# A change to a kernel

A Trainium2 kernel in raw Bass. Each change is traced through the code before it is run; then its result is given, and at the end why.

## The inputs

From the reference program:

~~~python
kernel_name = 'mk_adaln_d1_jaxref_r4_e0b12a'
_drawn_inputs = setup_inputs
def setup_inputs(seed: int=0):
    np.random.seed(seed)
    _w = jnp.asarray
    def _L0_attn_setup():
        import jax, jax.numpy as jnp
        import numpy as np
        key = jax.random.key(seed)
        k1, k2, k3 = jax.random.split(key, 3)
        N, S, D = (8, 512, 256)
        x = jax.random.normal(k1, (N, S, D), dtype=jnp.float32)
        std = np.sqrt(2.0 / D).astype(np.float32)
        w_lhs = jax.random.normal(k2, (1, 1, D), dtype=jnp.float32) * std
        w_rhs = jax.random.normal(k3, (1, 1, D), dtype=jnp.float32) * std
        return {'x': x, 'w_lhs': w_lhs, 'w_rhs': w_rhs}
    _L0_attn_in = _L0_attn_setup()
    def _L0_ffn_setup():
        import jax, jax.numpy as jnp
        import numpy as np
        HIDDEN = 256
        INTER = 1024
        key = jax.random.key(seed)
        k1, k2, k3, k4, k5 = jax.random.split(key, 5)
        hidden_states = jax.random.normal(k1, (4, 512, HIDDEN), dtype=jnp.float32)
        W1 = jax.random.normal(k2, (HIDDEN, INTER), dtype=jnp.float32) * (1.0 / np.sqrt(HIDDEN))
        b1 = jax.random.normal(k3, (INTER,), dtype=jnp.float32) * 0.02
        W2 = jax.random.normal(k4, (INTER, HIDDEN), dtype=jnp.float32) * (1.0 / np.sqrt(INTER))
        b2 = jax.random.normal(k5, (HIDDEN,), dtype=jnp.float32) * 0.02
        return {'hidden_states': hidden_states, 'W1': W1, 'b1': b1, 'W2': W2, 'b2': b2}
    _L0_ffn_in = _L0_ffn_setup()
    _L0_c = _w((lambda *s: np.random.randn(*s).astype(np.float32) * 0.05)(8, 256))
    _L0_wmod = _w((lambda *s: np.random.randn(*s).astype(np.float32) * 0.05)(256, 6 * 256) * 256 ** (-0.5))
    _d = {'L0_attn_x': _L0_attn_in['x'], 'L0_attn_w_lhs': _L0_attn_in['w_lhs'], 'L0_attn_w_rhs': _L0_attn_in['w_rhs'], 'L0_ffn_W1': _L0_ffn_in['W1'], 'L0_ffn_b1': _L0_ffn_in['b1'], 'L0_ffn_W2': _L0_ffn_in['W2'], 'L0_ffn_b2': _L0_ffn_in['b2'], 'L0_c': _L0_c, 'L0_wmod': _L0_wmod}
    _x0 = _d['L0_attn_x']
    _d['L0_attn_x'] = jax.random.normal(jax.random.fold_in(jax.random.key(seed), 1), (8, 1024, 256), dtype=_x0.dtype)
    del _x0
    return _d
def setup_inputs(seed=0):
    import zlib
    import numpy as np
    out = dict(_drawn_inputs(seed))
    spreads = {}
    factors = {'L0_attn_w_lhs': 8.0, 'L0_attn_w_rhs': 8.0, 'L0_ffn_b1': 8.0, 'L0_ffn_b2': 8.0}
    for name, (base, spread) in spreads.items():
        noise = np.random.default_rng([zlib.crc32(name.encode()), seed]).standard_normal(out[name].shape)
        drawn = base * np.exp(spread * noise) if base else spread * noise
        out[name] = jnp.asarray(drawn.astype(out[name].dtype))
    for name, factor in factors.items():
        out[name] = (out[name] * factor).astype(out[name].dtype)
    return out
~~~

## The kernel

This version passes the check below. Parts that the changes do not touch are left out, as marked.

~~~python
from contextlib import ExitStack
import concourse.bass as bass
from concourse import mybir
F32 = mybir.dt.float32
F32R = mybir.dt.float32r
ALU = mybir.AluOpType
ACT = mybir.ActivationFunctionType
AX = mybir.AxisListType
P = 128
EPS = 1e-5
BEFORE_STEPS = {
    "pe": """
        MA.0+ T0.0+ MF.1+ MF.0+ T0.1+ SA.0+
    """,
    "act": """
        MA.0+ T0.0+ T0.1+
    """,
    "dve": """
        L1.0+ SI.0+ N0.0+ L1.1+ T0.0+ N0.1+ T0.1+
    """,
    "pool": """
        L1.0+ N0.0+ L1.1+ N0.1+
    """,
    "sp": """
    """,
}
FIRST_STEPS = {
    "pe": """
        SC.0 MF.2 MF.3 SC.1 MD.0 SC.2 SC.3 SC.4 MB.0 SC.5 SC.6 SC.7 AV.0 MB.1 AV.1 AV.2 AV.3 AV.4 AV.5 AV.6
        TP.0 WR.0 AV.7
    """,
    "act": """
        WS.0 EU.0 EX.0 EU.1 EU.2 EX.1 EU.3 L1.0+ EX.2 TH.0+ EX.3 EX.4 EX.5 EX.6 TH.1+ MC.0 EX.7 T2.0
    """,
    "dve": """
        SC.0 MF.0 L1.0+ SC.1 GA.0 SC.2 BH.0+ SC.3 SC.4 SU.0 SU.1 SC.5 SU.2 SC.6 SC.7 SU.3 SB.0 SB.1 SB.2
        SB.3 L1.1+ AV.0 SB.4 SB.5 AV.1 BH.1+ AV.2 SB.6 AV.3 TH.0+ AV.4 SB.7 AV.5 XG.0 TH.1+ AV.6 AV.7 T2.0
        XG.1 VO.0
    """,
    "pool": """
        L1.0+ N1.0+ WS.0 XC.0 XC.1 L1.1+ XC.2 N1.1+ XC.3 L2.0 N2.0 L2.1
    """,
    "sp": """
        AM.0 GB.0 SH.0+ RH.0+ XT.1+ SH.1+ RH.1+ X0.0+
    """,
}
SECOND_STEPS = {
    "pe": """
# ... lines 49 to 71 left out
STEPS = {
# ... lines 73 to 96 left out
LAST_STEPS = {
# ... lines 98 to 110 left out
    """,
    "pool": """
        N2.1- F.0- F.1- XC.0 F.2- F.3- XC.1 F.4- F.5- F.6- XC.2 F.7- F.8- XC.3 F.9- F.10- F.11- L2.0 N2.0
        F.12- F.13- F.14- F.15- L2.1
    """,
    "sp": """
        AM.0 SW.0 SR.0 GA.0- S2.1- X1.0 SW.1 R2.1- SR.1 S2.0 GB.0 O0.0- R2.0 O1.0- O1.1-
    """,
}
AFTER_STEPS = {
    "pe": """
        F.0- F.1- F.2- F.3- F.4- F.5- G.0- G.1- G.2- G.3- G.4- F.6- G.5- F.7- F.8- G.6- F.9- G.7- F.10-
        F.11- G.8- F.12- F.13- G.9- G.10- F.14- G.11- G.12- F.15- G.13- G.14- G.15-
    """,
    "act": """
        F.0- F.1- F.2- F.3- F.4- F.5- T2.1- F.6- F.7- F.8- F.9- F.10- F.11- F.12- F.13- F.14- F.15-
    """,
    "dve": """
        B2.1- XG.2- XG.3- T2.1- OUT.0- OUT.1-
    """,
    "pool": """
        N2.1- F.0- F.1- F.2- F.3- F.4- F.5- F.6- F.7- F.8- F.9- F.10- F.11- F.12- F.13- F.14- F.15-
    """,
    "sp": """
        GA.0- S2.1- R2.1- O0.0- O1.0- O1.1-
    """,
}
class Phase:
    def __init__(self, orders, which, turn_base):
        suffixes = {"-": "prev", "+": "next"}
        self.steps = {}
        for engine, order in orders.items():
            self.steps[engine] = []
            for step in order.split():
                if suffixes.get(step[-1], "this") in which:
                    kind, number = step.rstrip("+-").split(".")
                    self.steps[engine].append((kind, int(number)))
        self.has = which
        self.turn_base = turn_base
        self.turns = [step for step in self.steps["dve"] if step[0] in ("TH", "T2")]
    def turn(self, b, kind, n):
        return self.turn_base(b) + self.turns.index((kind, n))
def phases(NB):
    made = {}
    def add(name, which, turn_base, steps):
        made[name] = Phase(steps, which, turn_base)
        return len(made[name].turns)
# ... lines 158 to 165 left out
def block_kernel(nc, x, w_lhs, w_rhs, W1, b1, W2, b2, cT, wmod, out):
    NB, ROWS, D = x.shape
    FF = W1.shape[1]
    T = ROWS // P
    DK = D // P
    FT = FF // P
    HR = ROWS // 2
    HT = T // 2
    QP = 32
    Q = P // QP
    RING = 3
    VW = D + 2
    assert T == 8 and DK == 2 and FT == 8 and HR == 512 and NB >= 4
    NF = 2 * FT
    first_col = [P * j for j in range(T)]
    first_col[3], first_col[7] = 2 * P, 6 * P
    PH = phases(NB)
    x_rows = x.rearrange("b (h t p) d -> b h p t d", p=P, h=2)
    out_rows = out.rearrange("b (h t p) d -> b h p t d", p=P, h=2)
    mod_rows = nc.dram_tensor("mod_rows", [NB, 4, D], F32, kind="Internal").ap()
    score_blocks = nc.dram_tensor("score_blocks", [2, P, Q * 2 * P], F32, kind="Internal").ap()
    block_rows = nc.dram_tensor("block_rows", [P, D * HT], F32, kind="Internal").ap()
    with ExitStack() as ctx:
        sb = lambda name, shape, dt=F32: ctx.enter_context(nc.sbuf_tensor(name, shape, dt))
        psum = lambda name, shape: ctx.enter_context(nc.psum_tensor(name, shape, F32))
        sem = lambda name: ctx.enter_context(nc.semaphore(name))
        ident = sb("ident", [P, P])
        W1hi, W1lo = sb("W1hi", [P, DK, FF], F32R), sb("W1lo", [P, DK, FF], F32R)
        W2hi, W2lo = sb("W2hi", [P, FT, D], F32R), sb("W2lo", [P, FT, D], F32R)
# ... lines 195 to 198 left out
        attn_mod, gb_b2, gb_all = sb("attn_mod", [P, 2, D]), sb("gb_b2", [P, D]), sb("gb_all", [P, D])
        S = sb("S", [P, T, ROWS])
        with nc.sbuf_tensor("W1_sb", [P, DK, FF], F32) as W1_sb, nc.sbuf_tensor("W2_sb", [P, FT, D], F32) as W2_sb:
            pass
        with nc.sbuf_tensor("stage", [P, 2, Q, HT, 2, QP], F32) as stage, nc.sbuf_tensor("between", [P, 2, T, P], F32), \
                nc.sbuf_tensor("lower", [P, 2, Q, HT, 2, QP], F32) as lower:
            pass
        Phi, Plo = sb("Phi", [P, RING, T, P], F32R), sb("Plo", [P, RING, T, P], F32R)
        with nc.sbuf_tensor("L_first", [P, DK, ROWS], F32) as L_first, nc.sbuf_tensor("R_first", [P, DK, ROWS], F32) as R_first:
# ... lines 208 to 210 left out
        with nc.sbuf_tensor("V_unsplit", [P, T, 2 * VW], F32) as V_unsplit:
            V_first = V_unsplit[:, :, VW:2 * VW]
        V = sb("V", [P, T, 2 * VW], F32R)
        x_cur = sb("x_cur", [P, T, D])
        x_mlp = sb("x_mlp", [P, T, D])
        ln_v, ln_t = sb("ln_v", [P, HT, D]), sb("ln_t", [P, HT, D])
# ... lines 217 to 220 left out
        hid = sb("hid", [P, 2, HR])
        hid_hi, hid_lo = sb("hid_hi", [P, RING, HR], F32R), sb("hid_lo", [P, RING, HR], F32R)
# ... lines 223 to 239 left out
        row_cols = hid[:, 0, 256:256 + NB * 4 * DK]
        by_batch = hid[0:NB * 4 * DK, 0, 384:384 + P]
        score = [psum("score0", [P, ROWS]), psum("score1", [P, ROWS])]
        col = [psum("col0", [P, HR]), psum("col1", [P, HR])]
        acc = psum("acc", [P, 2, 2, D])
        mod_a_ps = score[1][:, 0:2 * DK * NB]
        mod_b_ps = acc[:, 0, 0, 0:4 * DK * NB]
        by_batch_ps = acc[0:NB * 4 * DK, 1, 0, 0:P]
        max_ps = score[1]
        featT_ps = [[col[0][:], col[1][:]], [score[1][:, 0:HR], score[1][:, HR:ROWS]]]
        first_max = [col[0], col[1]]
        first_turn = [score[1][:, 0:HR], score[1][:, HR:ROWS]]
        av_ps = [score[0][:, 0:VW], score[0][:, HR:HR + VW]]
        c_in, scale_in, bias_in = sem("c_in"), sem("scale_in"), sem("bias_in")
        wmod_a_in, wmod_b_in, w_in = sem("wmod_a_in"), sem("wmod_b_in"), sem("w_in")
        mods_stored = sem("mods_stored")
        ln1_in = sem("ln1_in")
        x_in = [sem("x_in0"), sem("x_in1")]
        attn_mod_in, gb_b2_in, gb_in = sem("attn_mod_in"), sem("gb_b2_in"), sem("gb_in")
        stored = [sem("stored0"), sem("stored1")]
        passed = sem("passed")
        const_ready, pool_const = sem("const_ready"), sem("pool_const")
        silu_step, sig_step = sem("silu_step"), sem("sig_step")
        modT_mm, mod_mm, mod_step = sem("modT_mm"), sem("mod_mm"), sem("mod_step")
        row_cols_ready = sem("row_cols_ready")
        modT_ready, mods_ready = sem("modT_ready"), sem("mods_ready")
        w_hi_ready, w_ready = sem("w_hi_ready"), sem("w_ready")
        scores_done, scores_read = sem("scores_done"), sem("scores_read")
# ... lines 268 to 270 left out
        sub_upper, exp_upper = sem("sub_upper"), sem("exp_upper")
# ... lines 272 to 274 left out
        mod_l_ready, mod_r_ready = sem("mod_l_ready"), sem("mod_r_ready")
        av_done, av_read, inv_ready = sem("av_done"), sem("av_read"), sem("inv_ready")
        av_scaled, x2_stats, x2_mv = sem("av_scaled"), sem("x2_stats"), sem("x2_mv")
        xc_done, xg_done = sem("xc_done"), sem("xg_done")
        ln1_stats, ln1_mv, ln1_eps, ln1_rstd, ln1_done = sem("ln1_stats"), sem("ln1_mv"), sem("ln1_eps"), sem("ln1_rstd"), sem("ln1_done")
        ln2_eps, ln2_rstd, ln2_done = sem("ln2_eps"), sem("ln2_rstd"), sem("ln2_done")
        v_mean, v_ln, v_hi, v_done = sem("v_mean"), sem("v_ln"), sem("v_hi"), sem("v_done")
        col_done, col_read = sem("col_done"), sem("col_read")
        mod_a_ready, mod_b_ready = sem("mod_a_ready"), sem("mod_b_ready")
        feat_hi, feat_done = sem("feat_hi"), sem("feat_done")
        hid_hi_done, hid_lo_done = sem("hid_hi_done"), sem("hid_lo_done")
        acc_first_done, acc_done, acc_mul, out_done = sem("acc_first_done"), sem("acc_done"), sem("acc_mul"), sem("out_done")
        def wait(eng, semaphore, value):
            if not (isinstance(value, int) and value <= 0):
                eng.wait_ge(semaphore, value)
        def wait_apart(eng, semaphore, value):
            eng.wait_ge(semaphore, value)
            eng.sem_inc(passed, 1)
        def over_batches(eng, part):
            part(-1, PH["before"])
            part(0, PH["first"])
            part(1, PH["second"])
            with eng.Fori(2, NB - 1) as b:
                part(b, PH["middle"])
            part(NB - 1, PH["last"])
            part(NB, PH["after"])
        block = ctx.enter_context(nc.Block())
        @block.sync
        def _(sp):
# ... lines 304 to 320 left out
            def store_blocks(turn):
                sp.wait_ge(blocks_done, turn + 1)
                sp.dma_start(block_rows, blocks[:]).then_inc(blocks_stored, 16)
            def load_turned(turn, without_dma):
                sp.wait_ge(blocks_stored, 16 * (turn - without_dma) + 16)
                for q in range(Q):
                    cols = slice(q * DK * P, (q + 1) * DK * P)
                    sp.dma_start(blocks[q * QP:(q + 1) * QP, :].rearrange("a (i f) -> a i f", i=Q),
                                 block_rows[:, cols].rearrange("(i a) f -> a i f", a=QP)).then_inc(turned, 16)
            def part(b, ph):
                f = b - 1
                for kind, n in ph.steps["sp"]:
                    if kind == "AM":
                        if ph is PH["second"]:
                            sp.wait_ge(av_read, T)
                        else:
                            wait(sp, xc_done, T // 2 * b)
                        sp.dma_start(attn_mod[:].rearrange("p a d -> p (a d)"),
                                     mod_rows[b, 0:2, :].rearrange("a d -> (a d)").partition_broadcast(P)).then_inc(attn_mod_in, 16)
                    elif kind == "GA":
                        sp.dma_start(gb_all[:], mod_rows[f, 2, :].partition_broadcast(P)).then_inc(gb_in, 16)
                    elif kind == "GB":
                        sp.dma_start(gb_b2[:], mod_rows[b, 3, :].partition_broadcast(P)).then_inc(gb_b2_in, 16)
                    elif kind == "S2":
                        store_blocks(ph.turn(b, "T2", n))
                    elif kind == "R2":
                        load_turned(ph.turn(b, "T2", n), 0 if ph is PH["first"] else 1)
                    elif kind == "SH":
                        store_blocks(ph.turn(b, "TH", n))
                    elif kind == "RH":
                        load_turned(ph.turn(b, "TH", n), 0 if ph is PH["first"] else 1)
                    elif kind == "SW":
                        sp.wait_ge(stage_done, HT * (b - 1) + 2 * n + 2)
                        sp.dma_start(score_blocks[n], stage[:, n].rearrange("p u v t r -> p (u v t r)")).then_inc(stage_stored, 16)
                    elif kind == "SR":
                        sp.wait_ge(stage_stored, 16 * (2 * b + n - 1))
                        for u in range(Q):
                            sp.dma_start(lower[u * QP:(u + 1) * QP, n].rearrange("a u v t r -> a u (v t r)"),
                                         score_blocks[n][:, u * 2 * P:(u + 1) * 2 * P].rearrange("(u a) f -> a u f", a=QP)).then_inc(scores_turned, 16)
                    elif kind == "XT":
                        sp.wait_ge(blocks_done, ph.turn(b, "TH", 0) + 1 if n == 1 else ph.turn(b, "T2", 1) + 1)
                        sp.dma_start(ln_t[:], x_rows[b + 1, n]).then_inc(ln1_in, 16)
                    elif kind == "X1":
                        sp.wait_ge(xg_done, T // 2 * b)
                        sp.dma_start(x_cur[:, HT:T, :], x_rows[b, 1]).then_inc(x_in[1], 16)
                    elif kind == "X0":
                        sp.wait_ge(xg_done, T // 2 * b + 2)
                        if ph is PH["first"]:
                            sp.wait_ge(ln2_done, 1)
                        sp.dma_start(x_cur[:, 0:HT, :], x_rows[b + 1, 0]).then_inc(x_in[0], 16)
                    elif kind == "O0":
                        sp.wait_ge(out_done, 4 * f + 2)
                        sp.dma_start(out_rows[f, 0], x_mlp[:, 0:HT, :]).then_inc(stored[0], 16)
                    elif kind == "O1":
                        sp.wait_ge(out_done, 4 * f + 3 + n)
                        sp.dma_start(out_rows[f, 1][:, 2 * n:2 * n + 2, :],
                                     x_mlp[:, HT + 2 * n:HT + 2 * n + 2, :]).then_inc(stored[1], 16)
            part(0, PH["first"])
            part(1, PH["second"])
            with sp.Fori(2, NB - 1) as b:
                part(b, PH["middle"])
            part(NB - 1, PH["last"])
            part(NB, PH["after"])
            sp.wait_ge(stored[0], 16 * NB)
            sp.wait_ge(stored[1], 32 * NB + 16)
        @block.tensor
        def _(pe):
            def wmod_part(kk, m, start, width):
                staged, at = (wmod_a, m * D) if m < 2 else (wmod_b, (m - 2) * D)
                return staged[:, kk, at + start:at + start + width]
            def keep_busy(count):
                for _ in range(count):
                    nc.tensor.matmul(score[0][:, 0:P], ident[:], ident[:], start=True, stop=True)
            def modulation_by_feature(part, modT, spare):
                for k in range(DK):
                    for kk in range(DK):
                        last = nc.tensor.matmul(modT[:, k * NB:(k + 1) * NB], wmod_part(kk, part, k * P, P), siluT[:, kk, :],
                                                start=(kk == 0), stop=(kk == DK - 1))
                    keep_busy(spare)
                return last
            def part(b, ph):
                f = b - 1
                def second_layer(i):
                    slot, it = i % RING, i % FT
                    pe.wait_ge(hid_hi_done, NF * f + i + 1)
                    if i == 0:
                        pe.wait_ge(xg_done, T // 2 * f + T // 2)
                    elif it == 0:
                        pe.wait_ge(out_done, 4 * f + 2)
                    for tiles in [range(HT)] if it < FT - 1 else [range(0, 2), range(2, HT)]:
                        for t in tiles:
                            o, hi = acc[:, t // 2, t % 2, :], hid_hi[:, slot, t * P:(t + 1) * P]
                            nc.tensor.matmul(o, hi, W2hi[:, it, :], start=(it == 0 and t % 2 == 0), stop=False, skip_group_check=True)
                            nc.tensor.matmul(o, hi, W2lo[:, it, :], start=False, stop=False, skip_group_check=True)
                        if tiles[0] == 0:
                            pe.wait_ge(hid_lo_done, NF * f + i + 1)
                        for t in tiles:
                            o, lo = acc[:, t // 2, t % 2, :], hid_lo[:, slot, t * P:(t + 1) * P]
                            last = nc.tensor.matmul(o, lo, W2hi[:, it, :], start=False, stop=(it == FT - 1), skip_group_check=True)
                        if tiles[-1] == 1:
                            last.then_inc(acc_first_done, 1)
                    last.then_inc(acc_done, 1)
                for kind, n in ph.steps["pe"]:
                    if kind == "SC":
                        if ph is PH["first"] and n == 0:
                            pe.wait_ge(l_ready, 2 * DK)
                            pe.wait_ge(r_ready, 2 * DK)
                        elif n == 0:
                            pe.wait_ge(feat_done, DK * (ph.turn_base(b) - 1))
                            pe.wait_ge(av_read, T * b - 1)
                        elif ph is PH["first"] and n == 1:
                            pe.wait_ge(modT_ready, 2)
# ... lines 433 to 436 left out
                        else:
                            pe.wait_ge(scores_read, T * b + n - 1)
                        at = first_col[n]
                        left = 0 if n < HT or ph is PH["first"] else HR
                        for lo_col in range(left, ROWS, HR):
# ... lines 442 to 447 left out
                            if n == 0 and lo_col == HR:
                                wait(pe, av_read, T * b)
                            o = score[n % 2][:, start_col:lo_col + HR]
                            tile, cols = slice(n * P, (n + 1) * P), slice(start_col, lo_col + HR)
# ... lines 452 to 458 left out
                        for i in range(left // P, at // P):
                            if i == at // P - 1:
                                pe.wait_ge(scores_read, T * b + i + 1)
                            last = nc.tensor.transpose(score[n % 2][:, i * P:(i + 1) * P], S[:, i, n * P:(n + 1) * P], ident[:])
                        last.then_inc(scores_done, 1)
                    elif kind == "F":
                        half, it = n // FT, n % FT
                        if it == 0:
                            pe.wait_ge(feat_done, DK * (ph.turn_base(b) + half))
                        pe.wait_ge(col_read, NF * f + n + 1)
                        tile, cols = slice(it * P, (it + 1) * P), slice(half * HR, (half + 1) * HR)
                        for kk in range(DK):
                            nc.tensor.matmul(col[n % 2][:], W1hi[:, kk, tile], h2hi[:, kk, cols], start=(kk == 0), stop=False)
                            nc.tensor.matmul(col[n % 2][:], W1hi[:, kk, tile], h2lo[:, kk, cols], start=False, stop=False)
                            last = nc.tensor.matmul(col[n % 2][:], W1lo[:, kk, tile], h2hi[:, kk, cols], start=False, stop=(kk == DK - 1))
                        last.then_inc(col_done, 1)
                    elif kind == "G":
                        second_layer(n)
                    elif kind == "MA":
                        pe.wait_ge(pool_const, 2)
                        keep_busy(20)
                        pe.wait_ge(silu_step, 1)
                        pe.wait_ge(wmod_a_in, 16)
                        for at, m in enumerate((1, 0)):
                            last = modulation_by_feature(m, mod_a_ps[:, at * DK * NB:(at + 1) * DK * NB], 1)
                        last.then_inc(modT_mm, 1)
                        keep_busy(2)
                    elif kind == "T0":
                        pe.wait_ge(v_first[n], HT)
                        if n == 1:
                            pe.wait_ge(modT_ready, 2)
# ... lines 490 to 503 left out
                    elif kind == "MD":
                        pe.wait_ge(row_cols_ready, 1)
                        nc.tensor.transpose(by_batch_ps, row_cols, ident[:]).then_inc(mod_mm, 1)
                    elif kind == "WR":
                        pe.wait_ge(w_ready, 2)
                    elif kind == "MB":
                        pe.wait_ge(scores_read, T * b + HT * (n + 1))
                        if ph is not PH["first"] and n == 1:
                            pe.wait_ge(max_ready, b)
                        for j in range(n * HT, (n + 1) * HT):
                            o = max_ps[:, j * P:(j + 1) * P]
                            if ph is PH["first"]:
                                o = first_max[n][:, j % HT * P:(j % HT + 1) * P]
                            last = nc.tensor.transpose(o, row_max[:, j:j + 1].broadcast_to([P, P]), ident[:])
                        last.then_inc(max_done, 1)
                    elif kind == "TP":
                        pe.wait_ge(ln2_done, 1)
                        for kk in range(DK):
                            for t in range(HT):
                                last = nc.tensor.transpose(first_turn[kk][:, t * P:(t + 1) * P], ln_t[:, t, kk * P:(kk + 1) * P], ident[:])
                            last.then_inc(featT_done if kk == 0 else blocks_done, 1)
                    elif kind == "AV":
                        if n >= 2:
                            pe.wait_ge(av_read, T * b + n - 1)
                        slot, o = n % RING, av_ps[n % 2]
                        if ph is PH["first"]:
                            if n == 0:
                                pe.wait_ge(scores_read, T - 1)
                            if n < HT:
                                pe.wait_ge(exp_upper, n + 1)
                            for t in range(T):
                                if t == (HT if n < HT else 0):
                                    pe.wait_ge(exp_done, n + 1)
                                last = nc.tensor.matmul(o, S[:, t, n * P:(n + 1) * P], V_first[:, t, :], start=(t == 0), stop=(t == T - 1))
                            last.then_inc(av_done, 1)
                            continue
                        pe.wait_ge(phi_done, T * (b - 1) + n + 1)
                        if n == 0:
                            pe.wait_ge(v_done, 2 * b)
                        for t in range(T):
                            nc.tensor.matmul(o, Phi[:, slot, t, :], V[:, t, 0:VW], start=(t == 0), stop=False)
                            nc.tensor.matmul(o[:, 0:D], Phi[:, slot, t, :], V[:, t, VW:VW + D], start=False, stop=False)
                        pe.wait_ge(plo_done, T * (b - 1) + n + 1)
# ... lines 547 to 551 left out
        def _(act):
# ... lines 553 to 555 left out
            def part(b, ph):
                f = b - 1
                for kind, n in ph.steps["act"]:
                    if kind == "F":
                        act.wait_ge(col_done, NF * f + n + 1)
                        if n >= 2:
                            act.wait_ge(hid_lo_done, NF * f + n - 1)
                        nc.scalar.activation(hid[:, n % 2, :], col[n % 2][:], ACT.Relu, bias=b1T[:, n % FT:n % FT + 1]).then_inc(col_read, 1)
                        act.wait_ge(col_read, NF * f + n + 3)
                        if n >= RING:
                            act.wait_ge(acc_done, NF * f + n - RING + 1)
                        nc.scalar.activation(hid_hi[:, n % RING, :], hid[:, n % 2, :], ACT.Copy).then_inc(hid_hi_done, 1)
                    elif kind in ("TH", "T2"):
                        mod = mod_a if kind == "TH" else mod_b
# ... lines 570 to 575 left out
                        if not by_tensor:
                            act.wait_ge(turned, 16 * Q * (turn if ph is PH["first"] else turn - 1) + 16 * Q)
                        for kk in range(DK):
                            wait(act, feat_done, DK * turn + kk - 1)
# ... lines 580 to 586 left out
                            if kind == "TH":
                                if n == 0 and kk == 0:
                                    act.wait_ge(scores_done, T * b + T)
                                nc.scalar.activation(Lhi[:, kk, cols], featT[:, kk, :], ACT.Copy, scale=wl[:, kk:kk + 1])
                                nc.scalar.activation(Rhi[:, kk, cols], featT[:, kk, :], ACT.Copy, scale=wr[:, kk:kk + 1]).then_inc(feat_hi, 1)
                            else:
                                nc.scalar.activation(h2hi[:, kk, cols], featT[:, kk, :], ACT.Copy).then_inc(feat_hi, 1)
                    elif kind == "WS":
                        act.wait_ge(bias_in, 32)
                        act.wait_ge(w_in, 32)
                        nc.scalar.activation(W1hi[:], W1_sb[:], ACT.Copy).then_inc(w_hi_ready, 1)
                        nc.scalar.activation(W2hi[:], W2_sb[:], ACT.Copy).then_inc(w_hi_ready, 1)
                    elif kind == "L1" and n == 0:
                        nc.scalar.activation(mod_a[:], mod_cols[:, b + 1, 0:2 * DK], ACT.Copy).then_inc(mod_a_ready, 1)
# ... lines 601 to 623 left out
                    elif kind == "VN":
# ... lines 625 to 627 left out
                        for t in range(HT):
                            i = n * HT + t
                            nc.scalar.activation(ln_v[:, t, :], x_cur[:, i, :], ACT.Identity, bias=nm1[:, i:i + 1]).then_inc(v_mean, 1)
                    elif kind == "V":
                        act.wait_ge(v_ln, HT * (2 * b + n - 1))
# ... lines 633 to 650 left out
        def _(dve):
            V_ = nc.vector
# ... lines 653 to 655 left out
            def silu():
                dve.wait_ge(sig_step, 1)
                V_.tensor_scalar(sig1, sig, 1.0, None, ALU.add).then_inc(sig_step, 1)
                dve.wait_ge(sig_step, 2)
                V_.reciprocal(sig2, sig1).then_inc(sig_step, 1)
                dve.wait_ge(sig_step, 3)
                V_.tensor_tensor(siluT, cT_sb, sig2, ALU.mult).then_inc(silu_step, 1)
            def modulation_by_feature(first, modT):
                modT = modT.rearrange("p (n b) -> p b n", b=NB)
                for n in range(2):
                    V_.tensor_scalar(mod_cols[:, :, (first + n) * DK:(first + n + 1) * DK], modT[:, :, n * DK:(n + 1) * DK],
                                     1.0 - n, None, ALU.add).then_inc(modT_ready, 1)
# ... lines 668 to 685 left out
            def part(b, ph):
                f = b - 1
                for kind, n in ph.steps["dve"]:
# ... lines 689 to 730 left out
                    elif kind == "SM":
# ... lines 732 to 735 left out
                        V_.tensor_tensor(Plo[:, n % RING, :, :], S[:, :, n * P:(n + 1) * P],
                                         Phi[:, n % RING, :, :].bitcast(F32), ALU.subtract).then_inc(plo_done, 1)
                    elif kind == "AV":
                        e, product = T * b + n + 1, av_ps[n % 2][:, 0:D]
                        dve.wait_ge(av_done, e)
                        V_.reciprocal(inv_sum[:], av_ps[n % 2][:, D:D + 1]).then_inc(inv_ready, 1)
                        dve.wait_ge(inv_ready, e)
                        if ph is PH["first"]:
                            if n == 0:
                                dve.wait_ge(attn_mod_in, 16)
                            V_.scalar_tensor_tensor(product, product, inv_sum[:], attn_mod[:, 0, :], ALU.mult, ALU.mult).then_inc(av_scaled, 1)
                            dve.wait_ge(av_scaled, e)
                        dve.wait_ge(xc_done, T // 2 * b + n // 2 + 1)
                        if ph is PH["first"]:
                            V_.tensor_tensor(x_cur[:, n, :], product, x_cur[:, n, :], ALU.add).then_inc(av_read, 1)
                        else:
                            V_.scalar_tensor_tensor(x_cur[:, n, :], product, inv_sum[:], x_cur[:, n, :], ALU.mult, ALU.add).then_inc(av_read, 1)
                        dve.wait_ge(av_read, e)
                        V_.bn_stats(stats[:, n % HT, :], x_cur[:, n, :]).then_inc(x2_stats, 1)
                        wait_apart(dve, x2_stats, e)
# ... lines 756 to 779 left out
                    elif kind == "N0":
                        dve.wait_ge(ln1_rstd, n + 1)
                        for i in range(n * HT, n * HT + 2):
                            V_.tensor_scalar(V_first[:, i, 0:D], x_cur[:, i, :], nm1[:, i:i + 1], rs1[:, i:i + 1], ALU.add, ALU.mult).then_inc(v_first[n], 1)
                    elif kind == "T0":
                        cols = slice(n * HR, (n + 1) * HR)
                        if n == 0:
                            dve.wait_ge(modT_ready, 2)
                            dve.wait_ge(scale_in, 32)
                            V_.tensor_tensor(mod_r[:].rearrange("p (n k) -> p n k", k=DK), mod_cols[:, 0, 0:2 * DK].rearrange("p (n k) -> p n k", k=DK),
                                             wr[:].unsqueeze(1).broadcast_to([P, 2, DK]), ALU.mult).then_inc(mod_r_ready, 1)
                            dve.wait_ge(mod_r_ready, 1)
                        for kk in (1, 0):
# ... lines 793 to 795 left out
                            V_.tensor_scalar(R_first[:, kk, cols], featT_ps[n][kk], mod_r[:, kk:kk + 1], mod_r[:, DK + kk:DK + kk + 1],
                                             ALU.mult, ALU.add).then_inc(r_ready, 1)
                    elif kind == "V":
                        tiles = slice(n * HT, (n + 1) * HT)
                        dve.wait_ge(v_hi, 2 * b + n - 1)
                        V_.tensor_tensor(V[:, tiles, 0:D], ln_v[:], V[:, tiles, VW:VW + D].bitcast(F32), ALU.subtract).then_inc(v_done, 1)
                    elif kind in ("BH", "B2"):
                        if kind == "BH":
# ... lines 804 to 812 left out
                    elif kind in ("TH", "T2"):
                        turn, cols = ph.turn(b, kind, n), slice(n * HR, (n + 1) * HR)
                        for kk in range(DK):
                            dve.wait_ge(feat_hi, DK * turn + kk + 1)
                            if kind == "TH":
                                V_.scalar_tensor_tensor(Llo[:, kk, cols], featT[:, kk, :], wl[:, kk:kk + 1],
                                                        Lhi[:, kk, cols].bitcast(F32), ALU.mult, ALU.subtract)
                                V_.scalar_tensor_tensor(Rlo[:, kk, cols], featT[:, kk, :], wr[:, kk:kk + 1],
                                                        Rhi[:, kk, cols].bitcast(F32), ALU.mult, ALU.subtract).then_inc(feat_done, 1)
                            else:
                                V_.tensor_tensor(h2lo[:, kk, cols], featT[:, kk, :], h2hi[:, kk, cols].bitcast(F32),
                                                 ALU.subtract).then_inc(feat_done, 1)
                    elif kind == "OUT":
                        if n == 0:
                            dve.wait_ge(gb_in, 16 * b)
                            dve.wait_ge(xg_done, T // 2 * b)
                        for a in range(2):
                            if a == 0:
                                dve.wait_ge(acc_first_done, 2 * f + n + 1)
                            else:
                                dve.wait_ge(acc_done, NF * f + FT * (n + 1))
                            V_.tensor_tensor(acc[:, a, :, :], acc[:, a, :, :], gb_all[:].unsqueeze(1).broadcast_to([P, 2, D]),
                                             ALU.mult).then_inc(acc_mul, 1)
                            tiles = slice(n * HT + 2 * a, n * HT + 2 * a + 2)
                            dve.wait_ge(acc_mul, 4 * f + 2 * n + a + 1)
                            V_.tensor_tensor(x_mlp[:, tiles, :], acc[:, a, :, :], x_mlp[:, tiles, :], ALU.add).then_inc(out_done, 1)
                    elif kind == "VL":
                        if n == 0:
                            dve.wait_ge(attn_mod_in, 16 * (b + 1))
                        for t in range(HT):
                            i = n * HT + t
                            dve.wait_ge(v_mean, HT * (2 * b + n - 2) + t + 1)
                            V_.scalar_tensor_tensor(ln_v[:, t, :], ln_v[:, t, :], rs1[:, i:i + 1], attn_mod[:, 0, :], ALU.mult, ALU.mult).then_inc(v_ln, 1)
                    elif kind == "VO":
                        for half in range(2):
                            V_.memset(V[:, :, half * VW + D:half * VW + D + 1].bitcast(F32), 1.0)
                            V_.memset(V[:, :, half * VW + D + 1:(half + 1) * VW].bitcast(F32), 0.0)
                    elif kind == "XG":
                        batch = b if n < 2 else f
                        if n in (0, 2):
                            wait(dve, stored[n // 2], 16 * batch if n == 0 else 32 * batch + 16)
                            dve.wait_ge(gb_b2_in, 16 * (batch + 1))
                        V_.tensor_tensor(x_mlp[:, 2 * n:2 * n + 2, :], x_cur[:, 2 * n:2 * n + 2, :],
                                        gb_b2[:].unsqueeze(1).broadcast_to([P, 2, D]), ALU.add).then_inc(xg_done, 1)
            over_batches(dve, part)
        @block.gpsimd
        def _(pool):
            G = nc.gpsimd
# ... lines 861 to 865 left out
            def statistics(mv, nm, rs, h, eps_done, rstd_done, count):
                tiles = slice(h * HT, (h + 1) * HT)
                G.tensor_scalar(nm[:, tiles], mv[:, tiles, 0], -1.0, 0.0, ALU.mult, ALU.add)
                G.tensor_scalar(var_eps[:], mv[:, tiles, 1], 1.0, EPS, ALU.mult, ALU.add).then_inc(eps_done, 1)
                pool.wait_ge(eps_done, count)
                G.tensor_tensor(rs[:, tiles], var_eps[:], half_power[:], ALU.pow).then_inc(rstd_done, 1)
            def normalise(out_tiles, in_tiles, nm, rs, h, rstd_done, count, done):
                wait_apart(pool, rstd_done, count)
                for t in range(HT):
                    i = h * HT + t
                    last = G.tensor_scalar(out_tiles[:, t, :], in_tiles[:, t, :], nm[:, i:i + 1], rs[:, i:i + 1], ALU.add, ALU.mult)
                last.then_inc(done, 1)
            def part(b, ph):
                f = b - 1
                for kind, n in ph.steps["pool"]:
                    if kind == "F":
                        pool.wait_ge(hid_hi_done, NF * f + n + 1)
                        G.tensor_tensor(hid_lo[:, n % RING, :], hid[:, n % 2, :], hid_hi[:, n % RING, :].bitcast(F32),
                                        ALU.subtract).then_inc(hid_lo_done, 1)
                    elif kind == "L1":
                        if "prev" in ph.has:
                            wait_apart(pool, v_ln, HT * (2 * b + n - 1))
                        wait_apart(pool, ln1_mv, HT * (2 * b + 3 + n))
                        statistics(mv1, nm1, rs1, n, ln1_eps, ln1_rstd, 2 * b + 3 + n)
                    elif kind == "L2":
                        wait_apart(pool, x2_mv, T * b + HT * (n + 1))
                        statistics(mv2, nm2, rs2, n, ln2_eps, ln2_rstd, 2 * b + n + 1)
                    elif kind == "N0":
                        pool.wait_ge(ln1_rstd, n + 1)
                        for i in range(n * HT + 2, (n + 1) * HT):
                            G.tensor_scalar(V_first[:, i, 0:D], x_cur[:, i, :], nm1[:, i:i + 1], rs1[:, i:i + 1], ALU.add, ALU.mult).then_inc(v_first[n], 1)
                    elif kind == "WS":
                        for i, (lo, hi, both) in enumerate(((W1lo, W1hi, W1_sb[:]), (W2lo, W2hi, W2_sb[:]))):
                            pool.wait_ge(w_hi_ready, i + 1)
                            chunk = lo.shape[1] // 2
                            for c in range(0, lo.shape[1], chunk):
                                for half in range(2):
                                    cols = slice(half * lo.shape[2] // 2, (half + 1) * lo.shape[2] // 2)
                                    last = G.tensor_tensor(lo[:, c:c + chunk, cols], both[:, c:c + chunk, cols], hi[:, c:c + chunk, cols].bitcast(F32), ALU.subtract)
                            last.then_inc(w_ready, 1)
                    elif kind == "N1":
                        normalise(ln_t, ln_t, nm1, rs1, n, ln1_rstd, 2 * b + 3 + n, ln1_done)
                    elif kind == "N2":
                        batch = b if n == 0 else f
                        if n == 1:
                            pool.wait_ge(blocks_done, ph.turn_base(b))
                        elif "next" in ph.has:
                            pool.wait_ge(blocks_done, ph.turn(b, "TH", 1) + 1)
                        else:
                            pool.wait_ge(blocks_done, ph.turn(b, "T2", 1) + 1)
                        normalise(ln_t, x_cur[:, n * HT:(n + 1) * HT, :], nm2, rs2, n, ln2_rstd, 2 * batch + n + 1, ln2_done)
                    elif kind == "XC":
                        if n == 0:
                            pool.wait_ge(attn_mod_in, 16 * (b + 1))
                        pair = x_cur[:, 2 * n:2 * n + 2, :]
                        if ph is PH["first"]:
                            pool.wait_ge(v_first[n // 2], HT)
                        else:
                            pool.wait_ge(v_ln, HT * (2 * b + n // 2 - 1))
                        G.tensor_tensor(pair, pair, attn_mod[:, 1:2, :].broadcast_to([P, 2, D]), ALU.add).then_inc(xc_done, 1)
            over_batches(pool, part)
def kernel(L0_attn_x, L0_attn_w_lhs, L0_attn_w_rhs, L0_ffn_W1, L0_ffn_b1, L0_ffn_W2, L0_ffn_b2, L0_c, L0_wmod):
# ... lines 928 to 930 left out
    def by_feature(v):
        return np.ascontiguousarray(np.asarray(v).reshape(-1, P).T)
# ... lines 933 to 944 left out
    args = [nc.dram_tensor(name, a.shape, mybir.dt.from_np(a.dtype), kind="ExternalInput").ap() for name, a in arrays.items()]
    out = nc.dram_tensor("out", arrays["x"].shape, F32, kind="ExternalOutput").ap()
# ... lines 947 to 950 left out
~~~

## The check

Each version is built for the chip and then run in the instruction-level simulator with its race detector on. The run must end, and the outputs must be finite and agree with the reference within bounds. A version can fail by a data race, a semaphore race, a deadlock, NaN or inf, wrong values, a read of memory that it has not written, or a refusal by the build. The simulator fills memory that was never written with NaN and refuses most reads of bytes that still belong to an earlier tile.

## Change 1, to the kernel above

~~~diff
--- before.py
+++ after.py
@@ -26,14 +26,14 @@
 }
 FIRST_STEPS = {
     "pe": """
-        SC.0 MF.2 MF.3 SC.1 MD.0 SC.2 SC.3 SC.4 MB.0 SC.5 SC.6 SC.7 AV.0 MB.1 AV.1 AV.2 AV.3 AV.4 AV.5 AV.6
-        TP.0 WR.0 AV.7
+        SC.0 MF.2 MF.3 SC.1 MD.0 SC.2 SC.3 SC.4 MB.0 SC.5 SC.6 SC.7 AU.0 AU.1 MB.1 AV.0 AV.1 AV.2 AV.3 AV.4 AV.5
+        AV.6 TP.0 WR.0 AV.7
     """,
     "act": """
-        WS.0 EU.0 EX.0 EU.1 EU.2 EX.1 EU.3 L1.0+ EX.2 TH.0+ EX.3 EX.4 EX.5 EX.6 TH.1+ MC.0 EX.7 T2.0
+        WS.0 EU.0 EU.1 EU.2 EX.0 EX.1 EU.3 EX.2 L1.0+ TH.0+ EX.3 EX.4 EX.5 EX.6 TH.1+ MC.0 EX.7 T2.0
     """,
     "dve": """
-        SC.0 MF.0 L1.0+ SC.1 GA.0 SC.2 BH.0+ SC.3 SC.4 SU.0 SU.1 SC.5 SU.2 SC.6 SC.7 SU.3 SB.0 SB.1 SB.2
+        SC.0 MF.0 L1.0+ SC.1 GA.0 SC.2 BH.0+ SC.3 SC.4 SU.0 SU.1 SC.5 SU.2 SC.6 SC.7 SB.0 SB.1 SU.3 SB.2
         SB.3 L1.1+ AV.0 SB.4 SB.5 AV.1 BH.1+ AV.2 SB.6 AV.3 TH.0+ AV.4 SB.7 AV.5 XG.0 TH.1+ AV.6 AV.7 T2.0
         XG.1 VO.0
     """,
@@ -120,19 +120,19 @@
 AFTER_STEPS = {
     "pe": """
         F.0- F.1- F.2- F.3- F.4- F.5- G.0- G.1- G.2- G.3- G.4- F.6- G.5- F.7- F.8- G.6- F.9- G.7- F.10-
-        F.11- G.8- F.12- F.13- G.9- G.10- F.14- G.11- G.12- F.15- G.13- G.14- G.15-
+        F.11- G.8- F.12- F.13- G.9- G.10- F.14- G.11- F.15- G.12- G.13- GT.0-
     """,
     "act": """
         F.0- F.1- F.2- F.3- F.4- F.5- T2.1- F.6- F.7- F.8- F.9- F.10- F.11- F.12- F.13- F.14- F.15-
     """,
     "dve": """
-        B2.1- XG.2- XG.3- T2.1- OUT.0- OUT.1-
+        B2.1- XG.2- XG.3- T2.1- OUT.0- F.15- OT.0-
     """,
     "pool": """
-        N2.1- F.0- F.1- F.2- F.3- F.4- F.5- F.6- F.7- F.8- F.9- F.10- F.11- F.12- F.13- F.14- F.15-
+        N2.1- F.0- F.1- F.2- F.3- F.4- F.5- F.6- F.7- F.8- F.9- F.10- F.11- F.12- F.13- F.14-
     """,
     "sp": """
-        GA.0- S2.1- R2.1- O0.0- O1.0- O1.1-
+        GA.0- S2.1- R2.1- O0.0- O1.0- OT.2- OT.3-
     """,
 }
 class Phase:
@@ -284,6 +284,7 @@
         feat_hi, feat_done = sem("feat_hi"), sem("feat_done")
         hid_hi_done, hid_lo_done = sem("hid_hi_done"), sem("hid_lo_done")
         acc_first_done, acc_done, acc_mul, out_done = sem("acc_first_done"), sem("acc_done"), sem("acc_mul"), sem("out_done")
+        last_lo_done, tile_done, tile_mul, tile_out = sem("last_lo_done"), sem("tile_done"), sem("tile_mul"), sem("tile_out")
         def wait(eng, semaphore, value):
             if not (isinstance(value, int) and value <= 0):
                 eng.wait_ge(semaphore, value)
@@ -371,8 +372,14 @@
                     elif kind == "O0":
                         sp.wait_ge(out_done, 4 * f + 2)
                         sp.dma_start(out_rows[f, 0], x_mlp[:, 0:HT, :]).then_inc(stored[0], 16)
+                    elif kind == "OT":
+                        sp.wait_ge(tile_out, n + 1)
+                        sp.dma_start(out_rows[f, 1][:, n, :], x_mlp[:, HT + n, :]).then_inc(stored[1], 16)
                     elif kind == "O1":
-                        sp.wait_ge(out_done, 4 * f + 3 + n)
+                        if ph is PH["after"]:
+                            sp.wait_ge(tile_out, 2)
+                        else:
+                            sp.wait_ge(out_done, 4 * f + 3 + n)
                         sp.dma_start(out_rows[f, 1][:, 2 * n:2 * n + 2, :],
                                      x_mlp[:, HT + 2 * n:HT + 2 * n + 2, :]).then_inc(stored[1], 16)
             part(0, PH["first"])
@@ -382,7 +389,7 @@
             part(NB - 1, PH["last"])
             part(NB, PH["after"])
             sp.wait_ge(stored[0], 16 * NB)
-            sp.wait_ge(stored[1], 32 * NB + 16)
+            sp.wait_ge(stored[1], 32 * NB + 32)
         @block.tensor
         def _(pe):
             def wmod_part(kk, m, start, width):
@@ -474,6 +481,19 @@
                         last.then_inc(col_done, 1)
                     elif kind == "G":
                         second_layer(n)
+                    elif kind == "GT":
+                        pe.wait_ge(hid_lo_done, NF * f + NF - 1)
+                        pe.wait_ge(hid_hi_done, NF * f + NF)
+                        for t in range(HT):
+                            o, cols = acc[:, t // 2, t % 2, :], slice(t * P, (t + 1) * P)
+                            for i in (NF - 2, NF - 1):
+                                slot, it = i % RING, i % FT
+                                nc.tensor.matmul(o, hid_hi[:, slot, cols], W2hi[:, it, :], start=False, stop=False, skip_group_check=True)
+                                nc.tensor.matmul(o, hid_hi[:, slot, cols], W2lo[:, it, :], start=False, stop=False, skip_group_check=True)
+                                if i == NF - 1 and t == 0:
+                                    pe.wait_ge(last_lo_done, 1)
+                                last = nc.tensor.matmul(o, hid_lo[:, slot, cols], W2hi[:, it, :], start=False, stop=(it == FT - 1), skip_group_check=True)
+                            last.then_inc(tile_done, 1)
                     elif kind == "MA":
                         pe.wait_ge(pool_const, 2)
                         keep_busy(20)
@@ -522,16 +542,21 @@
                             for t in range(HT):
                                 last = nc.tensor.transpose(first_turn[kk][:, t * P:(t + 1) * P], ln_t[:, t, kk * P:(kk + 1) * P], ident[:])
                             last.then_inc(featT_done if kk == 0 else blocks_done, 1)
+                    elif kind == "AU":
+                        if n == 0:
+                            pe.wait_ge(scores_read, T - 1)
+                        pe.wait_ge(exp_upper, n + 1)
+                        for t in range(HT):
+                            nc.tensor.matmul(av_ps[n], S[:, t, n * P:(n + 1) * P], V_first[:, t, :], start=(t == 0), stop=False)
                     elif kind == "AV":
                         if n >= 2:
                             pe.wait_ge(av_read, T * b + n - 1)
                         slot, o = n % RING, av_ps[n % 2]
                         if ph is PH["first"]:
-                            if n == 0:
-                                pe.wait_ge(scores_read, T - 1)
-                            if n < HT:
+                            upper = n < 2
+                            if not upper and n < HT:
                                 pe.wait_ge(exp_upper, n + 1)
-                            for t in range(T):
+                            for t in range(HT if upper else 0, T):
                                 if t == (HT if n < HT else 0):
                                     pe.wait_ge(exp_done, n + 1)
                                 last = nc.tensor.matmul(o, S[:, t, n * P:(n + 1) * P], V_first[:, t, :], start=(t == 0), stop=(t == T - 1))
@@ -822,6 +847,17 @@
                             else:
                                 V_.tensor_tensor(h2lo[:, kk, cols], featT[:, kk, :], h2hi[:, kk, cols].bitcast(F32),
                                                  ALU.subtract).then_inc(feat_done, 1)
+                    elif kind == "F":
+                        dve.wait_ge(hid_hi_done, NF * f + n + 1)
+                        V_.tensor_tensor(hid_lo[:, n % RING, :], hid[:, n % 2, :], hid_hi[:, n % RING, :].bitcast(F32),
+                                         ALU.subtract).then_inc(last_lo_done, 1)
+                    elif kind == "OT":
+                        for t in range(HT):
+                            o = acc[:, t // 2, t % 2, :]
+                            dve.wait_ge(tile_done, t + 1)
+                            V_.tensor_tensor(ln_v[:, t, :], o, gb_all[:], ALU.mult).then_inc(tile_mul, 1)
+                            dve.wait_ge(tile_mul, t + 1)
+                            V_.tensor_tensor(x_mlp[:, HT + t, :], ln_v[:, t, :], x_mlp[:, HT + t, :], ALU.add).then_inc(tile_out, 1)
                     elif kind == "OUT":
                         if n == 0:
                             dve.wait_ge(gb_in, 16 * b)
~~~

### Trace

1. The hunks, in order.
- FIRST_STEPS: pe gains AU.0, AU.1 before MB.1, with AV.0 after it; act and dve steps are reordered (EX.0 against EU.1 and EU.2, EX.2 against L1.0+, SU.3 against SB.0 and SB.1).
- AFTER_STEPS: GT.0 replaces G.14, G.15; F.15's low split moves from pool to dve; OT replaces OUT.1 and O1.1.
- New semaphores `last_lo_done`, `tile_done`, `tile_mul`, `tile_out`.
- sp: OT stores; O1 waits `tile_out` in "after"; final `stored[1]` wait +16.
- pe GT: matmuls into `acc`.
- pe AU/AV: first phase splits the `av_ps` groups of n=0,1.
- dve F writes `hid_lo`; dve OT reads `acc`, writes `ln_v`, `x_mlp`.

Constants: NB=8, T=8, HT=4, FT=8, NF=16, RING=3, VW=258; in "after" b=8, f=7.

2. AU accumulation. `score[0]` is [128,1024] fp32, two banks. `av_ps[0]` is columns 0..257 (first bank), `av_ps[1]` columns 512..769 (second bank). AU.n starts at t=0, runs t=0..3; AV.n for n<2 runs t=4..7, `start=(t == 0)` false, stop at t=7. Does a second start clear an open group? The Trainium skill, "PSUM — Partial Sum Buffer", says a start clears written-bits only in its own bank, so AU.1 leaves AU.0's bits alone. MB.1 in between writes `first_max[1]` = `col[1]`, another bank. Both sums are complete.

3. AU's write to `score[0]`. SC.6 (even n) is its last earlier user. AU.0 waits `scores_read >= 7`, the wait moved from AV.0, which covers the reads of SC.0..SC.6. AU.1 follows that wait on pe. AU.n waits `exp_upper >= n+1` before reading `S[:, 0:4, cols n]`; AV.n keeps `exp_done >= n+1` at t == HT. For n=2,3 `not upper and n < HT` keeps the `exp_upper` wait. No wait is lost.

4. Cycles in the first phase. The bodies of EU, EX, SU, SB and dve SC are left out. From the printed order: AU.1 needs `exp_upper >= 2`; act runs EU.0, EU.1 directly after WS.0, before any EX, and dve has SU.0, SU.1 before SC.5. In both versions MB.1 comes after dve SC.7 (`scores_read >= 8`). The new dve order puts SB.0, SB.1 before SU.3, and act matches it with EX.0, EX.1 before EU.3. AV.0 needs EX.0, and MB.1 now precedes AV.0. The printed waits form no cycle.

5. The `hid_lo_done` count. Base NF·f = 112. Pool now runs F.0..F.14, final value 127. G.13 waits 112+14 = 126; GT waits 112+15 = 127; act F.15 waits 112+14 = 126. All are reachable. `hid_hi_done` reaches 128 after act F.15, which waits `acc_done >= 112+13`, i.e. G.12. G.12 is issued after pe F.15 and waits `hid_hi_done >= 125` and `hid_lo_done >= 125`, from F.12. pe F.15 waits `col_read >= 128`; act F.n waits `col_read >= 112+n+3` after its own increment, so the offset is 2 and 128 is act F.13's Relu, which needs pe F.13 and `hid_lo_done >= 124`. Nothing there depends on G.12.

6. dve F.15. Slot 15 % 3 = 0, `hid[:, 1]`. It overwrites `hid_lo[:, 0]`, last read by G.12. Is G.12 finished? The wait `hid_hi_done >= 128` follows act's `acc_done >= 125`, which G.12's last matmul increments. The read of `hid[:, 1]` follows act's own `col_read` wait. On dve it comes after OUT.0, which needs only `acc_done >= 120`. All operands are SBUF, and dve already writes F32R in `Plo`. GT reads `hid_lo[:, 0]` after `last_lo_done >= 1`, placed at t=0, i=15, before the first such matmul. Slot 14 % 3 = 2 is covered by `hid_lo_done >= 127`. This access is ordered.

7. GT values. For each t, i=14 and 15 give it=6, 7, with three matmuls each, all without start, adding onto the group G.8 opened. The sum equals that of G.14 and G.15. `acc_done` and `acc_first_done` lose their last increments, and OUT.1, their consumer, is removed too. With OUT.1 go the waits `acc_first_done >= 16`, `acc_done >= 128`, `acc_mul`; `gb_in` and `xg_done` waits sit in OUT.0 and remain.

8. `acc` banks. `acc` is [128, 2, 2, 256] fp32: `acc[:, a]` is 2048 bytes, one bank. Tile t is `acc[:, t // 2, t % 2, :]`, so t=0,1 share bank A and t=2,3 share bank B. In the passing code OUT read bank A after `acc_first_done`, when tiles 0 and 1 were both finished, and bank B after `acc_done`.

9. OT by hand against GT.
- t=0: dve waits `tile_done >= 1`, then reads `acc[:, 0, 0, :]`, bank A, all 128 partitions. pe has no wait between tiles: after `last.then_inc(tile_done, 1)` it issues six matmuls of t=1 into `acc[:, 0, 1, :]`, also bank A.
- t=1: `tile_done >= 2`; pe is on bank B. Disjoint.
- t=2: `tile_done >= 3`; dve reads `acc[:, 1, 0, :]` while t=3 writes `acc[:, 1, 1, :]`, bank B.
- t=3: pe is finished.
Does any line hold the t=0 read until tile 1 is done, or hold pe until the read ends? GT waits only on `hid_lo_done`, `hid_hi_done`, `last_lo_done`; it never waits on `tile_mul`. For GT's matmuls dve waits only `tile_done >= t+1`. The Trainium skill, "PSUM — Partial Sum Buffer", states that a TensorE write and a VectorE read in one bank and quadrant collide even at disjoint columns, so guarding must be by bank. dve is idle at that point, having finished F.15 before GT's t=0 ends, so the overlap is immediate. This is an unordered bank conflict, at t=0 and again at t=2.

10. `ln_v` in OT. Its last earlier readers belong to the V steps of the last phase, partly left out. Each `ln_v[:, t]` write precedes its read through `tile_mul >= t+1`. `x_mlp[:, 4+t]` was written by XG.2, XG.3, covered by OUT.0's `xg_done >= 32`.

11. sp stores. O1.0 waits `tile_out >= 2` and stores tiles 4,5; OT.2 and OT.3 wait 3 and 4 and store tiles 6, 7, shape [128,256] on both sides. The last batch now has three increments of `stored[1]`. Total 7·32 + 48 = 272, plus the passing code's extra 16 (its constant 32·8+16 = 272 against 256 from O1, and XG's `32 * batch + 16` shows the same offset), gives 288 = `32 * NB + 32`. The final wait needs every increment, so it is unambiguous.

12. Weighing. Counts, stores and the AU split close on printed lines. The first-phase reorder runs earlier and rests partly on omitted bodies, leaving a possible but unshown fault. The fault that follows from printed lines on every schedule is the dve read of `acc[:, 0, 0, :]` unordered with GT's matmuls into `acc[:, 0, 1, :]` in the same bank. The forecast is a data race by PSUM bank conflict in the last batch's tail; a pass would need the detector to track PSUM by byte only.

Verdict before the run: it fails with a data race (chance of passing: 12 in 100).

### Result

The version failed with a data race.

~~~text
PsumBankConflict: PSUM bank conflict (core 0): DVE READ(acc) and the earlier PE WRITE(acc) both use PSUM bank 6, partitions 0-31, and nothing orders them: the earlier instruction is PE instruction #4467 and engine DVE is only synchronized with PE instructions through #4461.
Prior Instruction I-3035 :  PE Matmult out=[dt.float32@acc_set+256:[[1024, 128], [1, 256]]] in=[dt.float32r@W2hi_set+1792:[[2048, 128], [1, 256]], dt.float32r@hid_lo_set+128:[[1536, 128], [1, 128]]] start_tensor_calc=False stop_tensor_calc=True tile_size=(128, 128) tile_position=(0, 0)  update:S[tile_done]++1
Current Instruction I-5200 : DVE TensorTensor wait:S[tile_done]>=1 out=[dt.float32@ln_v_set:[[1024, 128], [1, 256]]] in=[dt.float32@acc_set:[[1024, 128], [1, 256]], dt.float32@gb_all_set:[[256, 128], [1, 256]]] op=AluOpType.mult  update:S[tile_mul]++1
~~~

## Trying a fix

Step 9 found it: PE #4467, the last of tile 1's six matmuls, writes `acc_set+256`; DVE reads `acc_set` after `tile_done` >= 1, covering PE only through #4461. Both use bank 6. Waits of 2 and 4 cover each bank, curing tile 2 as well.

~~~diff
--- before.py
+++ after.py
@@ -855,5 +855,5 @@
                         for t in range(HT):
                             o = acc[:, t // 2, t % 2, :]
-                            dve.wait_ge(tile_done, t + 1)
+                            dve.wait_ge(tile_done, t // 2 * 2 + 2)
                             V_.tensor_tensor(ln_v[:, t, :], o, gb_all[:], ALU.mult).then_inc(tile_mul, 1)
                             dve.wait_ge(tile_mul, t + 1)
~~~

Tiles 0 and 1 now wait for 2, tiles 2 and 3 for 4, so each bank's matmuls are finished before DVE reads it, while PE may write only the other bank. GT makes exactly four increments and waits on nothing that OT produces, so no cycle arises. `tile_mul`, `tile_out` and the stores keep their counts. The remaining risk is a fault in the last stores or left-out lines that the first error hid. Chance of passing: 90 in 100.

The patched version passed the check.

The pass confirms that waits of 2, 2, 4 and 4 order every OT read after its bank's matmuls; the patched version was not run on a chip. The patch cures the fault and changes no store and no increment. It gives up the overlap of tile 0's read with tile 1's matmuls and of tile 2's with tile 3's, while reads of bank A may still overlap matmuls into bank B. No other printed place needs the same mend.

## Why change 1 failed

The rule comes from the error text and from the Trainium skill, "PSUM — Partial Sum Buffer": two engines on one bank and quadrant collide even at disjoint columns. Before the change, `acc_first_done` and `acc_done` held each read until both tiles of its bank were finished. A chip would be harmed: by that page an overlap raises `PSUM_COLLISION`, status 1004, and colliding reads mostly return wrong data (not run).

The trace in hindsight. Step 9 decided it, on the bank layout of step 8. Its second conflict, at t=2, follows from the code but was not reported; the patched version orders that read too.

Step 6 is false in "needs only `acc_done >= 120`": OUT.0 also waits `gb_in >= 128`, `xg_done >= 32`, `acc_first_done >= 15` and `acc_mul` 29 and 30.

Steps 3, 4 and 10, and the extra 16 in step 11, rested on left-out lines. The patched version keeps the first-phase reorder, the AU split, OT's use of `ln_v` and the 288 count, which settles those doubts for the simulator.

To carry over. When a change makes a PSUM evacuation finer, reading each tile as soon as its matmuls finish, work out the bank and the 32-partition quadrants of every tile and check that no matmul still running writes the bank being read in a quadrant being read. A wait per tile is enough only where no matmul still running can write that tile's bank in that tile's quadrants. Here every tile covers all four quadrants, so the banks alone decide.
